# A change to a kernel

A Trainium2 kernel in raw Bass. Each change is traced through the code before it is run; then its result is given, and at the end why.

## The kernel

This version passes the check below. Parts that the changes do not touch are left out, as marked.

~~~python
import math
from contextlib import ExitStack
import concourse.bass as bass
from concourse import mybir
P = 128
ALU = mybir.AluOpType
ACT = mybir.ActivationFunctionType
AX = mybir.AxisListType
F32 = mybir.dt.float32
BF16 = mybir.dt.bfloat16
U8 = mybir.dt.uint8
I32 = mybir.dt.int32
LN_EPS = 1e-5
NORM_EPS = 1e-12
BALL_EPS = 1e-7
SLOPE = 0.2
MASKED = -9e15
def gnn_stack(nc, x_d, adj_d, Qw, Qb, Kw, Kb, Vw, Vb, a_rel, Pw, Pb, w_k, w_q, W2, a2, out_d):
    N, D = x_d.shape
    NT = N // P
    H = a_rel.shape[2]
    DM = Qw.shape[1]
    DC = DM // P
    REL = 2
    E = w_k.shape[1]
    HALF = 512
    TW = 2 * HALF
    NB = N // TW
    PARTS = 3
    DA = D + 1
    DX = D + 2
    RING = 16
    BLOCKS = N // HALF
    PER_HEAD = BLOCKS * NT
    PAIR = 2 * PER_HEAD
    SLOTS = 4
    NQ = 2 * REL * H
    ctx = ExitStack()
    with ctx:
        def sb(name, shape, dt=F32):
            return ctx.enter_context(nc.sbuf_tensor(name, shape, dt))
        big = sb("big", [P, NT * N])
        mask = sb("mask", [P, NT, N], U8)
        x = sb("x_nat", [P, NT, D])
        h = sb("h_nat", [P, NT, DX])
        hT = sb("hT", [P, N])
        work = sb("work", [P, NT, D])
        ident = sb("ident", [P, P])
        identb = sb("identb", [P, P], BF16)
        onesf = sb("onesf", [P, P])
        stat = sb("stat", [P, 8, NT])
        small = sb("small", [P, 64])
        op_l = sb("op_l", [P, 2, N], BF16)
        op_r = sb("op_r", [P, 2, N], BF16)
        wall = sb("wall", [DA, NQ])
        arel = sb("arel", [P, REL, 2 * DC, H])
        pb = sb("pb", [P, D])
        wkq = sb("wkq", [D, 2 * E])
# ... lines 59 to 63 left out
        def part(n, shape=None):
            v = big[:, at[0]:at[0] + n]
            at[0] += n
            return v
# ... lines 68 to 74 left out
        vp = part(NT * H * DA).rearrange("p (h t d) -> p h t d", h=H, t=NT)
        s_nat = part(NQ * NT).rearrange("p (q t) -> p q t", q=NQ)
        s_rem = part(NQ * NT).rearrange("p (q t) -> p q t", q=NQ)
        split = part(NQ * PARTS * NT // 2).bitcast(BF16).rearrange("p (q c t) -> p q c t", q=NQ, c=PARTS)
        splitT = part(NQ * PARTS * NT // 2).bitcast(BF16)
        m_nat = part(REL * H * NT).rearrange("p (q t) -> p q t", q=REL * H)
        m_tmp = part(REL * H * NT).rearrange("p (q t) -> p q t", q=REL * H)
        mT = part(P)
        wload = part(3 * DM).rearrange("p (w n) -> p w n", w=3)[0:DA, :, :]
        wT = part(3 * DC * DA).rearrange("p (w c n) -> p w c n", w=3, c=DC)
        pw = part(DC * D).rearrange("p (c n) -> p c n", c=DC)
        assert at[0] <= H * N
        adjb = ring.rearrange("p r n -> p (r n)").bitcast(BF16).rearrange("p (r n) -> p r n", n=N)
        NADJ = RING * HALF * 2 // N
        eT = big[:, :].rearrange("p (t n) -> p t n", t=NT)
        kqT = op_l[:, :, :].rearrange("p b n -> p (b n)").bitcast(F32)
        qT = op_r[:, :, :].rearrange("p b n -> p (b n)").bitcast(F32)
        y = sb("y_nat", [P, NT, D])
        yT = hT
        at[0] = 0
        lhs3 = part(N)
        rden = part(N)
        rdis = part(N)
        g3 = part(2 * NT * DX).rearrange("p (v t d) -> p v t d", v=2, t=NT)
        NW = 5
# ... lines 100 to 106 left out
        ps = ctx.enter_context(nc.psum_tensor("ps", [P, 8, HALF], F32))
        psb = ps[:, :, :].rearrange("p b n -> p (b n)").bitcast(BF16).rearrange("p (b n) -> p b n", b=8)
        split_d = nc.dram_tensor("split_scratch", [NQ, PARTS, N], BF16, kind="Internal").ap()
        split2_d = nc.dram_tensor("split2_scratch", [4, PARTS, N], BF16, kind="Internal").ap()
        m_d = nc.dram_tensor("max_scratch", [H, N], F32, kind="Internal").ap()
        m2_d = nc.dram_tensor("max2_scratch", [1, N], F32, kind="Internal").ap()
        vp_d = nc.dram_tensor("value_scratch", [H, P, NT * DA], F32, kind="Internal").ap()
# ... lines 114 to 123 left out
        s = {n: ctx.enter_context(nc.semaphore(n)) for n in names}
        adj_in = [ctx.enter_context(nc.semaphore(f"adj_in{n}")) for n in range(NADJ)]
        staged = [s["staged0"], s["staged1"]]
        STAGED = 16 * (4 * 2 + 2)
        def bc(v, n=D):
            return v.unsqueeze(2).to_broadcast([P, NT, n])
        def row_group(op, b, g, r0, n):
            return op[32 * g + r0:32 * g + r0 + n, b, :]
        block = ctx.enter_context(nc.Block())
        @block.sync
        def _(sp):
            def stage(b, sq, s2q, m_row, v_src):
                for g in range(4):
                    sp.dma_start(row_group(op_l, b, g, 0, PARTS), s2q(g // 2)).then_inc(staged[b], 16)
                    sp.dma_start(row_group(op_r, b, g, PARTS, PARTS), sq(g // 2)).then_inc(staged[b], 16)
                sp.dma_start(mrow[:, b, :], m_row.to_broadcast([P, N])).then_inc(staged[b], 16)
                sp.dma_start(vst[:, b, :, :].rearrange("p t d -> p (t d)"), v_src).then_inc(staged[b], 16)
# ... lines 141 to 152 left out
            with nc.allow_non_contiguous_dma(reason="128 values"):
                sp.dma_start(a12[:, :], a2.rearrange("(c p) o -> p (c o)", c=2)).then_inc(s["l12_in"], 16)
            sp.wait_ge(s["split_copied"], 1)
            for c in range(NQ * PARTS * NT // P):
                sp.dma_start(split_d.rearrange("q c (t n) -> (q c t) n", n=P)[c * P:(c + 1) * P, :],
                             splitT[:, c * P:(c + 1) * P]).then_inc(s["rows_out"], 16)
            sp.wait_ge(s["m_copied"], 1)
            sp.dma_start(m_d.rearrange("h (t n) -> (h t) n", n=P), mT[:, :]).then_inc(s["m_out"], 16)
            sp.wait_ge(s["vp_ones"], 1)
            sp.wait_ge(s["vp_read"], NT)
            sp.dma_start(vp_d.rearrange("h p n -> p h n"), vp.rearrange("p h t d -> p h (t d)"))\
                .then_inc(s["vp_out"], 16)
            sp.wait_ge(s["rows_out"], 16 * (NQ * PARTS * NT // P))
            sp.wait_ge(s["m_out"], 16)
            sp.wait_ge(s["vp_out"], 16)
            sp.wait_ge(s["ones"], 3)
            def stage_head(b, head):
                stage(b, lambda r: split_d[bass.ds(head + r * H, 1), :, :].rearrange("o c n -> (o c) n"),
                      lambda r: split_d[bass.ds(head + (REL + r) * H, 1), :, :].rearrange("o c n -> (o c) n"),
                      m_d[bass.ds(head, 1), :], vp_d[bass.ds(head, 1), :, :].rearrange("o p n -> (o p) n"))
            stage_head(0, 0)
            stage_head(1, 1)
            with sp.Fori(1, H // 2) as i:
                for b in range(2):
                    sp.wait_ge(s["acc_free"], i * (2 * BLOCKS) + (b - 1) * BLOCKS)
                    stage_head(b, i * 2 + b)
            sp.wait_ge(s["split_copied"], 2)
            sp.dma_start(split2_d.rearrange("q c (t n) -> (q c t) n", n=P)[0:96, :], splitT[0:96, 0:P])\
                .then_inc(s["rows_out"], 16)
            sp.dma_start(split2_d.rearrange("q c (t n) -> (q c t) n", n=P)[96:192, :], splitT[0:96, P:2 * P])\
                .then_inc(s["rows_out"], 16)
            sp.wait_ge(s["m_copied"], 2)
            sp.dma_start(m2_d.rearrange("h (t n) -> (h t) n", n=P), mT[0:NT, :]).then_inc(s["m_out"], 16)
# ... lines 186 to 188 left out
            for g in range(4):
                sp.dma_start(row_group(op_l, 0, g, 0, PARTS), split2_d[2 + g // 2, :, :]).then_inc(s["ops2"], 16)
                sp.dma_start(row_group(op_r, 0, g, PARTS, PARTS), split2_d[g // 2, :, :]).then_inc(s["ops2"], 16)
            sp.dma_start(mrow[:, 0, :], m2_d[0:1, :].to_broadcast([P, N])).then_inc(s["ops2"], 16)
            sp.wait_ge(s["x_ready"], 4)
            sp.dma_start(out_d.rearrange("(t p) d -> p t d", p=P), x[:, :, :]).then_inc(s["out_done"], 16)
            sp.wait_ge(s["out_done"], 16)
        TILES0 = H * PER_HEAD
        LAG_W, LAG_P = 5, 7
        @block.gpsimd
        def _(pool):
            for t in range(NADJ):
                pool.dma_start(adjb[:, t, :], adj_d[t * P:(t + 1) * P, :]).then_inc(adj_in[t], 16)
            pool.memset(ident[:, :], 0.0).then_inc(s["ids"], 1)
            pool.memset(identb[:, :], 0.0).then_inc(s["ids"], 1)
            pool.wait_ge(s["ids"], 2)
            for m in (ident, identb):
                pool.affine_select(out=m[:, :], in_=m[:, :], compare_op=ALU.not_equal, fill=1.0, base=0,
                                   pattern=[[-1, P]], channel_multiplier=1).then_inc(s["ids2"], 1)
            pool.memset(op_l[:, :, :], 1.0).then_inc(s["ones"], 1)
            pool.memset(op_r[:, :, :], 1.0).then_inc(s["ones"], 1)
            pool.memset(onesf[:, :], 1.0).then_inc(s["ones"], 1)
            for t in range(NADJ, NT):
                pool.wait_ge(s["adj_turned"], 2 * (t - NADJ) + 2)
                pool.dma_start(adjb[:, t % NADJ, :], adj_d[t * P:(t + 1) * P, :])\
                    .then_inc(adj_in[t % NADJ], 16)
            def shift(k, kk, b):
                i0 = kk // NT % BLOCKS * HALF
                pool.wait_ge(s["leaked"], k + 1)
                pool.tensor_tensor(ring[:, kk % RING, :], ring[:, kk % RING, :], mrow[:, b, i0:i0 + HALF],
                                   ALU.subtract).then_inc(s["shifted"], 1)
            with pool.Fori(0, H // 2) as i:
                for kk in range(PAIR):
                    shift(i * PAIR + kk, kk, kk // PER_HEAD)
            pool.wait_ge(s["big_bias"], 1)
            pool.wait_ge(s["e_products"], NB * NT)
            pool.memset(op_l[:, :, :], 1.0).then_inc(s["ones"], 1)
            pool.memset(op_r[:, :, :], 1.0).then_inc(s["ones"], 1)
            for kk in range(PER_HEAD):
                shift(TILES0 + kk, kk, 0)
            for k in range(NB * NT + 1):
                if k < NB * NT:
                    u = k % NW
                    pool.wait_ge(s["logs"], 2 * k + 2)
                    pool.tensor_tensor(wB[:, u, :], wB[:, u, :], wA[:, u, :], ALU.subtract).then_inc(s["ratio"], 1)
                if k >= 1:
                    u = (k - 1) % NW
                    pool.wait_ge(s["l2"], k)
                    pool.tensor_tensor(wD[:, u, :], wD[:, u, :], wC[:, u, :], ALU.subtract).then_inc(s["art"], 1)
        @block.vector
        def _(dve):
            chain = [0]
            def link(ins):
                chain[0] += 1
                ins.then_inc(s["dve_chain"], 1)
                dve.wait_ge(s["dve_chain"], chain[0])
            def ts(out, in_, s1, s2, o0, o1=None):
                if o1 is None:
                    return dve.tensor_scalar(out, in_, s1, None, o0)
                return dve.tensor_scalar(out, in_, s1, s2, o0, o1)
            def tt(out, a, b, op):
                return dve.tensor_tensor(out, a, b, op)
            roots = [0]
            def root(dst, var):
                ts(stat[:, 4, :], var, 1.0, None, ALU.mult).then_inc(s["ln_var"], 1)
                roots[0] += 1
                dve.wait_ge(s["ln_std"], roots[0])
                link(dve.reciprocal(stat[:, 6, :], stat[:, 5, :]))
                link(tt(stat[:, 6, :], stat[:, 6, :], var, ALU.mult))
                link(tt(stat[:, 6, :], stat[:, 6, :], stat[:, 5, :], ALU.add))
                link(ts(stat[:, 6, :], stat[:, 6, :], 0.5, None, ALU.mult))
                link(dve.reciprocal(dst, stat[:, 6, :]))
            def center(v):
                link(dve.reduce_sum(stat[:, 0, :], v, AX.X))
                link(ts(stat[:, 0, :], stat[:, 0, :], 1.0 / D, None, ALU.mult))
                link(tt(work[:, :, :], v, bc(stat[:, 0, :]), ALU.subtract))
            def sum_squares(dst, v, scratch):
                link(tt(scratch, v, v, ALU.mult))
                link(dve.reduce_sum(dst, scratch, AX.X))
            def layer_norm(last=True):
                center(x[:, :, :])
                sum_squares(stat[:, 1, :], work[:, :, :], h[:, :, 0:D])
                link(ts(stat[:, 1, :], stat[:, 1, :], 1.0 / D, LN_EPS, ALU.mult, ALU.add))
                root(stat[:, 2, :], stat[:, 1, :])
                link(tt(work[:, :, :], work[:, :, :], bc(stat[:, 2, :]), ALU.mult))
                r = ts(h[:, :, 0:D], work[:, :, :], 0.0, None, ALU.max)
                if last:
                    r.then_inc(s["h_ready"], 1)
                else:
                    link(r)
            def split3(src, rem, dst):
                link(dve.tensor_copy(dst[:, :, 0, :], src))
                link(tt(rem, src, dst[:, :, 0, :], ALU.subtract))
                link(dve.tensor_copy(dst[:, :, 1, :], rem))
                link(tt(rem, rem, dst[:, :, 1, :], ALU.subtract))
                dve.tensor_copy(dst[:, :, 2, :], rem).then_inc(s["split_ready"], 1)
            def copy_h(n, rows):
                dve.wait_ge(s["h_turned"], n)
                dve.tensor_copy(hT[0:rows, 0:N // 2], ps[0:rows, 0:2, :].rearrange("p b n -> p (b n)"))\
                    .then_inc(s["hT_ready"], 1)
# ... lines 289 to 298 left out
            dve.tensor_copy(wall[:, :], ps[0:DA, 7, 0:NQ]).then_inc(s["wall_ready"], 1)
# ... lines 300 to 307 left out
            RH = REL * H
# ... lines 309 to 316 left out
            link(tt(m_nat, m_nat, m_tmp, ALU.max))
            tt(m_tmp[:, 0:H, :], m_nat[:, 0:H, :], m_nat[:, H:RH, :], ALU.max).then_inc(s["m_ready"], 1)
            dve.wait_ge(s["split_turned"], 1)
            dve.tensor_copy(splitT[:, :], psb[:, 0:2, 0:NQ * PARTS * NT // 2].rearrange("p b n -> p b n"))\
                .then_inc(s["split_copied"], 1)
            dve.wait_ge(s["m_turned"], 1)
            dve.tensor_copy(mT[:, :], ps[:, 7, 0:P]).then_inc(s["m_copied"], 1)
            HB = NT // 2
            for t in range(NT):
                dve.wait_ge(s["adj_turned"], 2 * t + 1)
                dve.tensor_copy(mask[:, 0:HB, t * P:(t + 1) * P],
                                psb[:, 0 + 2 * (t % 2), :].rearrange("p (j n) -> p j n", n=P)).then_inc(s["adj_copied"], 1)
            def select(k, kk):
                jt, i0 = kk % NT, kk // NT % BLOCKS * HALF
                dve.wait_ge(s["scores"], k + 1)
                dve.sem_inc(s["scores_seen"], 1)
                dve.copy_predicated(ps[:, kk % SLOTS, :], mask[:, jt, i0:i0 + HALF], ps[:, 4 + kk % 2, :])\
                    .then_inc(s["selected"], 1)
            def leak(k, kk):
                r = ring[:, kk % RING, :]
                dve.wait_ge(s["relus"], k + 1)
                dve.scalar_tensor_tensor(r, ps[:, kk % SLOTS, :], SLOPE, r, ALU.mult, ALU.add)\
                    .then_inc(s["leaked"], 1)
            def take_sums(k, kk, head):
                blk = kk // NT
                dve.wait_ge(s["products"], k + 1)
                dst = outT[0:DA, bass.ds(head, 1), :] if not isinstance(head, int) else outT[0:DA, head:head + 1, :]
                i0 = blk % BLOCKS * HALF
                dve.tensor_copy(dst.rearrange("p o n -> p (o n)")[:, i0:i0 + HALF], ps[0:DA, 6 + blk % 2, :])\
                    .then_inc(s["acc_free"], 1)
            def tiles(base, n, head0, carried, drain):
                for kk in range(n + (LAG_P + 2 if drain else 0)):
                    if kk < n:
                        select(base + kk, kk)
                    if (kk >= 1 or carried) and kk - 1 < n:
                        leak(base + kk - 1, kk - 1)
                    e = kk - LAG_P - 1
                    if e % NT == NT - 1 and (e >= 0 or carried) and e < n:
                        take_sums(base + e, e, head0 + e // PER_HEAD)
            tiles(0, PAIR, 0, False, False)
            with dve.Fori(1, H // 2) as i:
                tiles(i * PAIR, PAIR, i * 2, True, False)
            tiles(TILES0, 0, H, True, True)
# ... lines 360 to 378 left out
            link(ts(stat[:, 2, :], stat[:, 2, :], 1.0 / NORM_EPS, None, ALU.min))
            tt(h[:, :, 0:D], work[:, :, :], bc(stat[:, 2, :]), ALU.mult).then_inc(s["h_ready"], 1)
            copy_h(2, DA)
            dve.wait_ge(s["kq_done"], 1)
            dve.tensor_copy(kqT[0:E, :], ps[0:E, 0:4, :].rearrange("p b n -> p (b n)")).then_inc(s["kq_ready"], 1)
            dve.wait_ge(s["kqn_done"], 1)
            kq = ps[:, 4, 0:NT * 2 * E]
            v = work[:, :, :].rearrange("p a d -> p (a d)")[:, 0:NT * 2 * E]
            link(dve.tensor_copy(v, kq))
            link(tt(v, v, v, ALU.mult))
            link(dve.reduce_sum(stat[:, 0:2, :].rearrange("p a t -> p (a t)"), v.rearrange("p (m e) -> p m e", e=E), AX.X))
            dve.reduce_max(small[:, 0:2], stat[:, 0:2, :].rearrange("p a t -> p (a t)").rearrange("p (t w) -> p w t", w=2),
                           AX.X).then_inc(s["mx_done"], 1)
            dve.wait_ge(s["big_ready"], 1)
            link(dve.reduce_max(small[0:1, 2:4], ps[0:1, 5, 0:2 * P].rearrange("p (w n) -> p w n", w=2), AX.X))
            tt(small[0:1, 4:5], small[0:1, 2:3], small[0:1, 3:4], ALU.mult).then_inc(s["big_b"], 1)
            dve.wait_ge(s["big_s"], 1)
            ts(small[:, 6:7], ps[:, 5, 2 * P:2 * P + 1], -1.0, None, ALU.mult).then_inc(s["big_bias"], 1)
            for k in range(NB * NT):
                jt, b = k // NB, k % NB
# ... lines 399 to 422 left out
            dve.tensor_copy(w2T[:, :], ps[0:D, 4, 0:D]).then_inc(s["w_copied"], 1)
            dve.wait_ge(s["wa_done"], 2)
            dve.tensor_copy(w2a[:, :], ps[0:D, 5, 0:2]).then_inc(s["wall_ready"], 1)
# ... lines 426 to 445 left out
            dve.tensor_copy(splitT[0:96, 0:2 * P], psb[0:96, 0, 0:2 * P]).then_inc(s["split_copied"], 1)
# ... lines 447 to 469 left out
            LO, HI = 2.0 * math.log(BALL_EPS), 2.0 * math.log(1.0 - 1e-5)
# ... lines 471 to 506 left out
            def dot(dst, a, b):
                link(tt(w3[:, :, :], a, b, ALU.mult))
                link(dve.reduce_sum(dst, w3[:, :, :], AX.X))
# ... lines 510 to 545 left out
        def _(act):
            def root(n):
                act.wait_ge(s["ln_var"], n)
                act.activation(stat[:, 5, :], stat[:, 4, :], ACT.Sqrt).then_inc(s["ln_std"], 1)
            def copy_h(n, rows):
                act.wait_ge(s["h_turned"], n)
                act.activation(hT[0:rows, N // 2:N], ps[0:rows, 2:4, :].rearrange("p b n -> p (b n)"), ACT.Copy)\
                    .then_inc(s["hT_ready"], 1)
            root(1)
            copy_h(1, DA)
            for t in range(NT):
                act.wait_ge(s["vp_done"], t + 1)
                act.activation(vp[:, :, t, 0:D], ps[:, 4 + t % 2, :].rearrange("p (h d) -> p h d", h=H), ACT.Copy)\
                    .then_inc(s["vp_read"], 1)
            HB = NT // 2
            for t in range(NT):
                act.wait_ge(s["adj_turned"], 2 * t + 2)
                act.activation(mask[:, HB:NT, t * P:(t + 1) * P],
                               psb[:, 1 + 2 * (t % 2), :].rearrange("p (j n) -> p j n", n=P), ACT.Copy)\
                    .then_inc(s["adj_copied_b"], 1)
            def tiles(base, n, carried, drain):
                for kk in range(n + (LAG_W if drain else 0)):
                    if kk < n:
                        k = base + kk
                        act.wait_ge(s["selected"], k + 1)
                        if kk >= RING or carried:
                            act.wait_ge(s["products"], k - RING + 1)
                        act.activation(ring[:, kk % RING, :], ps[:, kk % SLOTS, :], ACT.Relu, scale=1.0 - SLOPE)\
                            .then_inc(s["relus"], 1)
                    m = kk - LAG_W
                    if m >= 0 or carried:
                        act.wait_ge(s["shifted"], base + m + 1)
                        act.activation(ring[:, m % RING, :], ring[:, m % RING, :], ACT.Exp).then_inc(s["weights"], 1)
# ... lines 579 to 582 left out
            root(2)
            root(3)
            copy_h(2, DA)
            act.wait_ge(s["kq_t"], 1)
            act.activation(qT[0:E, :], ps[0:E, 4:8, :].rearrange("p b n -> p (b n)"), ACT.Copy).then_inc(s["kq_ready"], 1)
            act.wait_ge(s["big_b"], 1)
            act.activation(small[0:1, 5:6], small[0:1, 4:5], ACT.Sqrt, scale=1.0 / E).then_inc(s["big_b"], 1)
            act.wait_ge(s["big_bias"], 1)
            for k in range(NB * NT):
                jt, b, p2 = k // NB, k % NB, k % 2
# ... lines 593 to 636 left out
        def _(pe):
            def turn(dst_bank, src, rows, sem, n=NT):
                for t in range(n):
                    r = pe.transpose(ps[0:rows, dst_bank + t // 4, t % 4 * P:(t % 4 + 1) * P], src(t), ident[:, :])
                r.then_inc(sem, 1)
# ... lines 642 to 644 left out
                for c in range(DC):
                    r = pe.transpose(ps[:, 4 + n, c * P:c * P + DA], wload[:, n, c * P:(c + 1) * P], ident[0:DA, 0:DA])
            r.then_inc(s["w_turned"], 1)
            pe.wait_ge(s["h_ready"], 1)
            turn(0, lambda t: h[:, t, 0:DA], DA, s["h_turned"])
            pe.wait_ge(s["w_copied"], 1)
            pe.wait_ge(s["a_in"], 16 * 3)
            for n in range(2):
                for r in range(REL):
                    for c in range(DC):
                        o = (n * REL + r) * H
                        m = pe.matmul(ps[0:DA, 7, o:o + H], wT[:, n, c, :], arel[:, r, n * DC + c, :],
                                      start=(c == 0), stop=(c == DC - 1))
            m.then_inc(s["wa_done"], 1)
            for hh in range(H):
                c, p0 = hh // 2, hh % 2 * D
                m = pe.matmul(ps[0:DA, 5 + hh % 2, c * D:(c + 1) * D], wT[p0:p0 + D, 2, c, :], pw[p0:p0 + D, c, :],
                              start=True, stop=True)
            m.then_inc(s["vw_done"], 1)
            pe.wait_ge(s["hT_ready"], 2)
            pe.wait_ge(s["wall_ready"], 1)
            for t in range(NT):
                m = pe.matmul(ps[:, 4, t * NQ:(t + 1) * NQ], hT[0:DA, t * P:(t + 1) * P], wall[:, :], start=True, stop=True)
            m.then_inc(s["s_done"], 1)
            RH = REL * H
            pe.wait_ge(s["mx_done"], 1)
            pe.transpose(ps[0:RH, 7, 0:P], small[:, 0:RH], ident[:, :]).then_inc(s["mx_read"], 1)
            pe.wait_ge(s["mxrow"], 1)
            pe.wait_ge(s["ones"], 3)
            pe.matmul(ps[:, 7, P:P + RH], onesf[0:RH, :], small[0:RH, 24:24 + RH], start=True, stop=True)\
                .then_inc(s["mxb"], 1)
            pe.wait_ge(s["split_ready"], 1)
            flat = split.rearrange("p q c t -> p (q c t)")
            nblk = NQ * PARTS * NT // P
            for c in range(nblk):
                o = c % (nblk // 2) * P
                r = pe.transpose(psb[:, c // (nblk // 2), o:o + P], flat[:, c * P:(c + 1) * P], identb[:, :])
            r.then_inc(s["split_turned"], 1)
            pe.wait_ge(s["m_ready"], 1)
            pe.transpose(ps[:, 7, 0:P], m_tmp[:, 0:H, :].rearrange("p h t -> p (h t)"), ident[:, :]).then_inc(s["m_turned"], 1)
            pe.wait_ge(s["vw_ready"], 1)
            for t in range(NT):
                if t >= 2:
                    pe.wait_ge(s["vp_read"], t - 1)
                pe.matmul(ps[:, 4 + t % 2, :], hT[0:DA, t * P:(t + 1) * P], wload[:, 2, :], start=True, stop=True)\
                    .then_inc(s["vp_done"], 1)
            HB = NT // 2
            pe.wait_ge(s["split_copied"], 1)
            for t in range(NT):
                pe.wait_ge(adj_in[t % NADJ], 16 * (t // NADJ + 1))
                if t >= 2:
                    pe.wait_ge(s["adj_copied"], t - 1)
                    pe.wait_ge(s["adj_copied_b"], t - 1)
                for w in range(2):
                    for j in range(HB):
                        r = pe.transpose(psb[:, w + 2 * (t % 2), j * P:(j + 1) * P],
                                         adjb[:, t % NADJ, (w * HB + j) * P:(w * HB + j + 1) * P], identb[:, :])
                    r.then_inc(s["adj_turned"], 1)
            def score(k, kk, carried):
                jt, i0, b = kk % NT, kk // NT % BLOCKS * HALF, kk // PER_HEAD
                if kk >= SLOTS or carried:
                    pe.wait_ge(s["leaked"], k - SLOTS + 1)
                if kk >= 2 or carried:
                    pe.wait_ge(s["selected"], k - 1)
                for r, bank in ((0, kk % SLOTS), (1, 4 + kk % 2)):
                    p0 = 32 * (2 * r + kk % 2)
                    m = pe.matmul(ps[:, bank, :], op_l[p0:p0 + 2 * PARTS, b, jt * P:(jt + 1) * P],
                                  op_r[p0:p0 + 2 * PARTS, b, i0:i0 + HALF], start=True, stop=True)
                m.then_inc(s["scores"], 1)
            def aggregate(k, kk, acc, carried):
                jt, blk, b = kk % NT, kk // NT, kk // PER_HEAD
                pe.wait_ge(s["weights"], k + 1)
                if jt == 0 and (blk >= 2 or carried):
                    pe.wait_ge(s["acc_free"], acc + blk - 1)
                pe.matmul(ps[0:DA, 6 + blk % 2, :], vst[:, b, jt, :], ring[:, kk % RING, :],
                          start=(jt == 0), stop=(jt == NT - 1)).then_inc(s["products"], 1)
            def tiles(base, n, step, acc, carried, drain):
                for kk in range(n + (LAG_P if drain else 0)):
                    if kk < n:
                        if kk % PER_HEAD == 0 and step is not None:
                            pe.wait_ge(staged[kk // PER_HEAD], (step + 1) * STAGED)
                        score(base + kk, kk, carried)
                    mm = kk - LAG_P
                    if mm >= 0:
                        aggregate(base + mm, mm, acc, carried)
                    elif carried:
                        aggregate(base + mm, mm + PAIR, acc - 2 * BLOCKS, carried)
            pe.wait_ge(s["adj_copied"], NT)
            pe.wait_ge(s["adj_copied_b"], NT)
            pe.wait_ge(s["m_copied"], 1)
            tiles(0, PAIR, 0, 0, False, False)
            with pe.Fori(1, H // 2) as i:
# ... lines 737 to 739 left out
            for t in range(NT):
# ... lines 741 to 745 left out
                r.then_inc(s["out_turned"], 1)
            pe.wait_ge(s["h_ready"], 2)
            turn(0, lambda t: h[:, t, 0:DA], DA, s["h_turned"])
            pe.wait_ge(s["hT_ready"], 4)
            for w, sem in ((1, s["kq_t"]), (0, s["kq_done"])):
                for c in range(4):
                    m = pe.matmul(ps[0:E, 4 * w + c, :], wkq[:, w * E:(w + 1) * E], hT[0:D, c * HALF:(c + 1) * HALF],
                                  start=True, stop=True)
                m.then_inc(sem, 1)
            pe.wait_ge(s["kq_ready"], 2)
            for t in range(NT):
                m = pe.matmul(ps[:, 4, t * 2 * E:(t + 1) * 2 * E], hT[0:D, t * P:(t + 1) * P], wkq[:, :], start=True, stop=True)
            m.then_inc(s["kqn_done"], 1)
            pe.wait_ge(s["mx_done"], 2)
            for w in range(2):
                r = pe.transpose(ps[0:1, 5, w * P:(w + 1) * P], small[:, w:w + 1], ident[:, :])
            r.then_inc(s["big_ready"], 1)
            pe.wait_ge(s["big_b"], 2)
            pe.matmul(ps[:, 5, 2 * P:2 * P + 1], onesf[0:1, :], small[0:1, 5:6], start=True, stop=True).then_inc(s["big_s"], 1)
            pe.wait_ge(s["big_bias"], 1)
            for k in range(NB * NT + 3):
                if k < NB * NT:
                    jt, b, p2 = k // NB, k % NB, k % 2
                    if k >= 2:
                        pe.wait_ge(s["e_exp"], k - 1)
                    for w in range(2):
                        m = pe.matmul(ps[:, 2 * p2 + w, :], qT[0:E, jt * P:(jt + 1) * P],
                                      kqT[0:E, b * TW + w * HALF:b * TW + (w + 1) * HALF], start=True, stop=True)
                    m.then_inc(s["e_scores"], 1)
                if k >= 3:
                    mm = k - 3
# ... lines 777 to 782 left out
            def turn_y(n, rows):
                pe.wait_ge(s["y_read"], 2 * n + 2)
                for t in range(NT):
                    r = pe.transpose(ps[:, t // 4, t % 4 * P:t % 4 * P + rows], yT[0:rows, t * P:(t + 1) * P],
                                     ident[0:rows, 0:rows])
                r.then_inc(s["y_turned"], 1)
# ... lines 789 to 862 left out
_INS = ['x', 'adj', 'L0_gnn_Qw', 'L0_gnn_Qb', 'L0_gnn_Kw', 'L0_gnn_Kb', 'L0_gnn_Vw', 'L0_gnn_Vb', 'L0_gnn_a',
        'L0_gnn_Pw', 'L0_gnn_Pb', 'L1_gnn_w_k', 'L1_gnn_w_q', 'L2_gnn_W', 'L2_gnn_a']
def kernel(**inputs):
# ... lines 866 to 871 left out
    for name in _INS:
        a = _np.ascontiguousarray(inputs[name])
        arrays[f"in_{name}_dram"] = a
        args.append(nc.dram_tensor(f"in_{name}_dram", a.shape, _mybir.dt.from_np(a.dtype), kind="ExternalInput").ap())
    out = nc.dram_tensor("out_dram", inputs["x"].shape, _mybir.dt.float32, kind="ExternalOutput").ap()
# ... lines 877 to 880 left out
~~~

## The check

Each version is built for the chip and then run in the instruction-level simulator with its race detector on. The run must end, and the outputs must be finite and agree with the reference within bounds. A version can fail by a data race, a semaphore race, a deadlock, NaN or inf, wrong values, a read of memory that it has not written, or a refusal by the build. The simulator fills memory that was never written with NaN and refuses most reads of bytes that still belong to an earlier tile.

## Change 1, to the kernel above

~~~diff
--- before.py
+++ after.py
@@ -87,9 +87,16 @@
         adjb = ring.rearrange("p r n -> p (r n)").bitcast(BF16).rearrange("p (r n) -> p r n", n=N)
         NADJ = RING * HALF * 2 // N
         eT = big[:, :].rearrange("p (t n) -> p t n", t=NT)
-        kqT = op_l[:, :, :].rearrange("p b n -> p (b n)").bitcast(F32)
-        qT = op_r[:, :, :].rearrange("p b n -> p (b n)").bitcast(F32)
+        Q_PART, K_PART = (0, 1, 0, 2, 0, 1), (0, 0, 1, 0, 2, 1)
+        ER = len(Q_PART) * E
+        qT, kT = op_l[:, 0, :], op_r[:, 0, :]
         y = sb("y_nat", [P, NT, D])
+        wflat = work[:, :, :].rearrange("p t d -> p (t d)")
+        KQ = NT * 2 * E
+        kq, kq_rem = wflat[:, 0:KQ], wflat[:, KQ:2 * KQ]
+        kq_part = wflat[:, 2 * KQ:2 * KQ + 3 * KQ // 2].bitcast(BF16).rearrange("p (c n) -> p c n", c=PARTS)
+        kq_slot = y[:, :, :].rearrange("p t d -> p (t d)")[:, 0:NT * ER].bitcast(BF16)\
+            .rearrange("p (w t e) -> p w t e", w=2, t=NT)
         yT = hT
         at[0] = 0
         lhs3 = part(N)
@@ -158,24 +165,28 @@
                              splitT[:, c * P:(c + 1) * P]).then_inc(s["rows_out"], 16)
             sp.wait_ge(s["m_copied"], 1)
             sp.dma_start(m_d.rearrange("h (t n) -> (h t) n", n=P), mT[:, :]).then_inc(s["m_out"], 16)
+            sp.wait_ge(s["rows_out"], 16 * (NQ * PARTS * NT // P))
+            sp.wait_ge(s["m_out"], 16)
+            sp.wait_ge(s["ones"], 3)
+            def stage_head(b, head, v_src):
+                stage(b, lambda r: split_d[bass.ds(head + r * H, 1), :, :].rearrange("o c n -> (o c) n"),
+                      lambda r: split_d[bass.ds(head + (REL + r) * H, 1), :, :].rearrange("o c n -> (o c) n"),
+                      m_d[bass.ds(head, 1), :], v_src)
+            def values(head):
+                return vp[:, head, :, :].rearrange("p t d -> p (t d)")
             sp.wait_ge(s["vp_ones"], 1)
             sp.wait_ge(s["vp_read"], NT)
-            sp.dma_start(vp_d.rearrange("h p n -> p h n"), vp.rearrange("p h t d -> p h (t d)"))\
-                .then_inc(s["vp_out"], 16)
-            sp.wait_ge(s["rows_out"], 16 * (NQ * PARTS * NT // P))
-            sp.wait_ge(s["m_out"], 16)
-            sp.wait_ge(s["vp_out"], 16)
-            sp.wait_ge(s["ones"], 3)
-            def stage_head(b, head):
-                stage(b, lambda r: split_d[bass.ds(head + r * H, 1), :, :].rearrange("o c n -> (o c) n"),
-                      lambda r: split_d[bass.ds(head + (REL + r) * H, 1), :, :].rearrange("o c n -> (o c) n"),
-                      m_d[bass.ds(head, 1), :], vp_d[bass.ds(head, 1), :, :].rearrange("o p n -> (o p) n"))
-            stage_head(0, 0)
-            stage_head(1, 1)
+            sp.wait_ge(s["adj_copied"], NT // 2)
+            sp.wait_ge(s["adj_copied_b"], 2 * NT - NT // 2)
+            stage_head(0, 0, values(0))
+            stage_head(1, 1, values(1))
+            for head in range(2, H):
+                sp.dma_start(vp_d[head, :, :], values(head)).then_inc(s["vp_out"], 16)
+            sp.wait_ge(s["vp_out"], 16 * (H - 2))
             with sp.Fori(1, H // 2) as i:
                 for b in range(2):
                     sp.wait_ge(s["acc_free"], i * (2 * BLOCKS) + (b - 1) * BLOCKS)
-                    stage_head(b, i * 2 + b)
+                    stage_head(b, i * 2 + b, vp_d[bass.ds(i * 2 + b, 1), :, :].rearrange("o p n -> (o p) n"))
             sp.wait_ge(s["split_copied"], 2)
             sp.dma_start(split2_d.rearrange("q c (t n) -> (q c t) n", n=P)[0:96, :], splitT[0:96, 0:P])\
                 .then_inc(s["rows_out"], 16)
@@ -194,6 +205,11 @@
             sp.dma_start(out_d.rearrange("(t p) d -> p t d", p=P), x[:, :, :]).then_inc(s["out_done"], 16)
             sp.wait_ge(s["out_done"], 16)
         TILES0 = H * PER_HEAD
+        ADJ_FIRST = 3
+        PROLOGUE = ([("adj", t) for t in range(ADJ_FIRST)] + [("hT", 0)]
+                    + [("value", 0), ("value", 1), ("adj", 3), ("value", 2), ("value", 3), ("adj", 4), ("value", 4),
+                       ("adj", 5), ("max", 0), ("value", 5), ("max", 1), ("value", 6), ("max", 2), ("value", 7)]
+                    + [x for t in range(6, NT) for x in ([("value", t + 2)] if t + 2 < NT else []) + [("adj", t)]])
         LAG_W, LAG_P = 5, 7
         @block.gpsimd
         def _(pool):
@@ -209,7 +225,7 @@
             pool.memset(op_r[:, :, :], 1.0).then_inc(s["ones"], 1)
             pool.memset(onesf[:, :], 1.0).then_inc(s["ones"], 1)
             for t in range(NADJ, NT):
-                pool.wait_ge(s["adj_turned"], 2 * (t - NADJ) + 2)
+                pool.wait_ge(s["adj_turned"], 2 * (t - NADJ + 1))
                 pool.dma_start(adjb[:, t % NADJ, :], adj_d[t * P:(t + 1) * P, :])\
                     .then_inc(adj_in[t % NADJ], 16)
             def shift(k, kk, b):
@@ -317,15 +333,15 @@
             link(tt(m_nat, m_nat, m_tmp, ALU.max))
             tt(m_tmp[:, 0:H, :], m_nat[:, 0:H, :], m_nat[:, H:RH, :], ALU.max).then_inc(s["m_ready"], 1)
             dve.wait_ge(s["split_turned"], 1)
-            dve.tensor_copy(splitT[:, :], psb[:, 0:2, 0:NQ * PARTS * NT // 2].rearrange("p b n -> p b n"))\
-                .then_inc(s["split_copied"], 1)
+            dve.tensor_copy(splitT[:, 0:2 * HALF], psb[:, 4, :])
+            dve.tensor_copy(splitT[:, 2 * HALF:], psb[:, 7, HALF:]).then_inc(s["split_copied"], 1)
             dve.wait_ge(s["m_turned"], 1)
             dve.tensor_copy(mT[:, :], ps[:, 7, 0:P]).then_inc(s["m_copied"], 1)
             HB = NT // 2
-            for t in range(NT):
+            for t in range(NT // 2, NT):
                 dve.wait_ge(s["adj_turned"], 2 * t + 1)
                 dve.tensor_copy(mask[:, 0:HB, t * P:(t + 1) * P],
-                                psb[:, 0 + 2 * (t % 2), :].rearrange("p (j n) -> p j n", n=P)).then_inc(s["adj_copied"], 1)
+                                psb[:, 2 * (t % 2), :].rearrange("p (j n) -> p j n", n=P)).then_inc(s["adj_copied"], 1)
             def select(k, kk):
                 jt, i0 = kk % NT, kk // NT % BLOCKS * HALF
                 dve.wait_ge(s["scores"], k + 1)
@@ -353,6 +369,9 @@
                     e = kk - LAG_P - 1
                     if e % NT == NT - 1 and (e >= 0 or carried) and e < n:
                         take_sums(base + e, e, head0 + e // PER_HEAD)
+            dve.wait_ge(s["vp_out"], 16 * (H - 2))
+            dve.wait_ge(staged[1], STAGED)
+            dve.wait_ge(staged[0], STAGED)
             tiles(0, PAIR, 0, False, False)
             with dve.Fori(1, H // 2) as i:
                 tiles(i * PAIR, PAIR, i * 2, True, False)
@@ -379,16 +398,24 @@
             link(ts(stat[:, 2, :], stat[:, 2, :], 1.0 / NORM_EPS, None, ALU.min))
             tt(h[:, :, 0:D], work[:, :, :], bc(stat[:, 2, :]), ALU.mult).then_inc(s["h_ready"], 1)
             copy_h(2, DA)
-            dve.wait_ge(s["kq_done"], 1)
-            dve.tensor_copy(kqT[0:E, :], ps[0:E, 0:4, :].rearrange("p b n -> p (b n)")).then_inc(s["kq_ready"], 1)
             dve.wait_ge(s["kqn_done"], 1)
-            kq = ps[:, 4, 0:NT * 2 * E]
-            v = work[:, :, :].rearrange("p a d -> p (a d)")[:, 0:NT * 2 * E]
-            link(dve.tensor_copy(v, kq))
-            link(tt(v, v, v, ALU.mult))
-            link(dve.reduce_sum(stat[:, 0:2, :].rearrange("p a t -> p (a t)"), v.rearrange("p (m e) -> p m e", e=E), AX.X))
+            link(dve.tensor_copy(kq, ps[:, 4, 0:KQ]))
+            link(dve.tensor_copy(kq_part[:, 0, :], kq))
+            link(tt(kq_rem, kq, kq_part[:, 0, :], ALU.subtract))
+            link(dve.tensor_copy(kq_part[:, 1, :], kq_rem))
+            link(tt(kq_rem, kq_rem, kq_part[:, 1, :], ALU.subtract))
+            link(dve.tensor_copy(kq_part[:, 2, :], kq_rem))
+            for w, parts in ((1, Q_PART), (0, K_PART)):
+                for n, c in enumerate(parts):
+                    r = dve.tensor_copy(kq_slot[:, w, :, n * E:(n + 1) * E],
+                                        kq_part[:, c, :].rearrange("p (t e) -> p t e", t=NT)[:, :, w * E:(w + 1) * E])
+            r.then_inc(s["kq_done"], 1)
+            link(tt(kq_rem, kq, kq, ALU.mult))
+            link(dve.reduce_sum(stat[:, 0:2, :].rearrange("p a t -> p (a t)"), kq_rem.rearrange("p (m e) -> p m e", e=E), AX.X))
             dve.reduce_max(small[:, 0:2], stat[:, 0:2, :].rearrange("p a t -> p (a t)").rearrange("p (t w) -> p w t", w=2),
                            AX.X).then_inc(s["mx_done"], 1)
+            dve.wait_ge(s["kq_t"], 1)
+            dve.tensor_copy(qT[0:ER, :].rearrange("p (b n) -> p b n", b=2), psb[0:ER, 0:2, :]).then_inc(s["kq_ready"], 1)
             dve.wait_ge(s["big_ready"], 1)
             link(dve.reduce_max(small[0:1, 2:4], ps[0:1, 5, 0:2 * P].rearrange("p (w n) -> p w n", w=2), AX.X))
             tt(small[0:1, 4:5], small[0:1, 2:3], small[0:1, 3:4], ALU.mult).then_inc(s["big_b"], 1)
@@ -551,18 +578,26 @@
                 act.wait_ge(s["h_turned"], n)
                 act.activation(hT[0:rows, N // 2:N], ps[0:rows, 2:4, :].rearrange("p b n -> p (b n)"), ACT.Copy)\
                     .then_inc(s["hT_ready"], 1)
-            root(1)
-            copy_h(1, DA)
-            for t in range(NT):
+            HB = NT // 2
+            def adj_out(t, w):
+                act.wait_ge(s["adj_turned"], 2 * t + w + 1)
+                act.activation(mask[:, w * HB:(w + 1) * HB, t * P:(t + 1) * P],
+                               psb[:, (2 * (t % 2) if t >= ADJ_FIRST else 2) + w, :].rearrange("p (j n) -> p j n", n=P),
+                               ACT.Copy).then_inc(s["adj_copied_b"], 1)
+            def value_out(t):
                 act.wait_ge(s["vp_done"], t + 1)
-                act.activation(vp[:, :, t, 0:D], ps[:, 4 + t % 2, :].rearrange("p (h d) -> p h d", h=H), ACT.Copy)\
+                act.activation(vp[:, :, t, 0:D], ps[:, 5 + t % 2, :].rearrange("p (h d) -> p h d", h=H), ACT.Copy)\
                     .then_inc(s["vp_read"], 1)
-            HB = NT // 2
-            for t in range(NT):
-                act.wait_ge(s["adj_turned"], 2 * t + 2)
-                act.activation(mask[:, HB:NT, t * P:(t + 1) * P],
-                               psb[:, 1 + 2 * (t % 2), :].rearrange("p (j n) -> p j n", n=P), ACT.Copy)\
-                    .then_inc(s["adj_copied_b"], 1)
+            for kind, t in PROLOGUE:
+                if kind == "adj":
+                    for w in range(2):
+                        if w or t < NT // 2:
+                            adj_out(t, w)
+                elif kind == "value":
+                    value_out(t)
+                elif kind == "hT":
+                    root(1)
+                    copy_h(1, DA)
             def tiles(base, n, carried, drain):
                 for kk in range(n + (LAG_W if drain else 0)):
                     if kk < n:
@@ -583,8 +618,9 @@
             root(2)
             root(3)
             copy_h(2, DA)
-            act.wait_ge(s["kq_t"], 1)
-            act.activation(qT[0:E, :], ps[0:E, 4:8, :].rearrange("p b n -> p (b n)"), ACT.Copy).then_inc(s["kq_ready"], 1)
+            act.wait_ge(s["kq_t"], 2)
+            act.activation(kT[0:ER, :].rearrange("p (b n) -> p b n", b=2), psb[0:ER, 2:4, :], ACT.Copy)\
+                .then_inc(s["kq_ready"], 1)
             act.wait_ge(s["big_b"], 1)
             act.activation(small[0:1, 5:6], small[0:1, 4:5], ACT.Sqrt, scale=1.0 / E).then_inc(s["big_b"], 1)
             act.wait_ge(s["big_bias"], 1)
@@ -645,61 +681,82 @@
                 for c in range(DC):
                     r = pe.transpose(ps[:, 4 + n, c * P:c * P + DA], wload[:, n, c * P:(c + 1) * P], ident[0:DA, 0:DA])
             r.then_inc(s["w_turned"], 1)
-            pe.wait_ge(s["h_ready"], 1)
-            turn(0, lambda t: h[:, t, 0:DA], DA, s["h_turned"])
-            pe.wait_ge(s["w_copied"], 1)
-            pe.wait_ge(s["a_in"], 16 * 3)
-            for n in range(2):
-                for r in range(REL):
-                    for c in range(DC):
-                        o = (n * REL + r) * H
-                        m = pe.matmul(ps[0:DA, 7, o:o + H], wT[:, n, c, :], arel[:, r, n * DC + c, :],
-                                      start=(c == 0), stop=(c == DC - 1))
-            m.then_inc(s["wa_done"], 1)
-            for hh in range(H):
-                c, p0 = hh // 2, hh % 2 * D
-                m = pe.matmul(ps[0:DA, 5 + hh % 2, c * D:(c + 1) * D], wT[p0:p0 + D, 2, c, :], pw[p0:p0 + D, c, :],
-                              start=True, stop=True)
-            m.then_inc(s["vw_done"], 1)
-            pe.wait_ge(s["hT_ready"], 2)
-            pe.wait_ge(s["wall_ready"], 1)
-            for t in range(NT):
-                m = pe.matmul(ps[:, 4, t * NQ:(t + 1) * NQ], hT[0:DA, t * P:(t + 1) * P], wall[:, :], start=True, stop=True)
-            m.then_inc(s["s_done"], 1)
             RH = REL * H
-            pe.wait_ge(s["mx_done"], 1)
-            pe.transpose(ps[0:RH, 7, 0:P], small[:, 0:RH], ident[:, :]).then_inc(s["mx_read"], 1)
-            pe.wait_ge(s["mxrow"], 1)
-            pe.wait_ge(s["ones"], 3)
-            pe.matmul(ps[:, 7, P:P + RH], onesf[0:RH, :], small[0:RH, 24:24 + RH], start=True, stop=True)\
-                .then_inc(s["mxb"], 1)
-            pe.wait_ge(s["split_ready"], 1)
-            flat = split.rearrange("p q c t -> p (q c t)")
+            HB = NT // 2
             nblk = NQ * PARTS * NT // P
-            for c in range(nblk):
-                o = c % (nblk // 2) * P
-                r = pe.transpose(psb[:, c // (nblk // 2), o:o + P], flat[:, c * P:(c + 1) * P], identb[:, :])
-            r.then_inc(s["split_turned"], 1)
-            pe.wait_ge(s["m_ready"], 1)
-            pe.transpose(ps[:, 7, 0:P], m_tmp[:, 0:H, :].rearrange("p h t -> p (h t)"), ident[:, :]).then_inc(s["m_turned"], 1)
-            pe.wait_ge(s["vw_ready"], 1)
-            for t in range(NT):
+            def adj_in_rows(t):
+                pe.wait_ge(adj_in[t % NADJ], 16 * (t // NADJ + 1))
+                before = t - 1 if t <= ADJ_FIRST else t - 2
+                if t == ADJ_FIRST + 1:
+                    before = t - 2
+                if before >= 0:
+                    pe.wait_ge(s["adj_copied_b"], min(2 * (before + 1), HB + before + 1))
+                    if before >= HB:
+                        pe.wait_ge(s["adj_copied"], before + 1 - HB)
+                for w in range(2):
+                    bank = (2 * (t % 2) if t >= ADJ_FIRST else 2) + w
+                    for j in range(HB):
+                        r = pe.transpose(psb[:, bank, j * P:(j + 1) * P],
+                                         adjb[:, t % NADJ, (w * HB + j) * P:(w * HB + j + 1) * P], identb[:, :])
+                    r.then_inc(s["adj_turned"], 1)
+            def features():
+                pe.wait_ge(s["h_ready"], 1)
+                pe.wait_ge(s["adj_copied_b"], 2 * ADJ_FIRST)
+                turn(0, lambda t: h[:, t, 0:DA], DA, s["h_turned"])
+                pe.wait_ge(s["w_copied"], 1)
+                pe.wait_ge(s["a_in"], 16 * 3)
+                for n in range(2):
+                    for r in range(REL):
+                        for c in range(DC):
+                            o = (n * REL + r) * H
+                            m = pe.matmul(ps[0:DA, 7, o:o + H], wT[:, n, c, :], arel[:, r, n * DC + c, :],
+                                          start=(c == 0), stop=(c == DC - 1))
+                m.then_inc(s["wa_done"], 1)
+                for hh in range(H):
+                    c, p0 = hh // 2, hh % 2 * D
+                    m = pe.matmul(ps[0:DA, 5 + hh % 2, c * D:(c + 1) * D], wT[p0:p0 + D, 2, c, :], pw[p0:p0 + D, c, :],
+                                  start=True, stop=True)
+                m.then_inc(s["vw_done"], 1)
+                pe.wait_ge(s["hT_ready"], 2)
+                pe.wait_ge(s["wall_ready"], 1)
+                for t in range(NT):
+                    m = pe.matmul(ps[:, 4, t * NQ:(t + 1) * NQ], hT[0:DA, t * P:(t + 1) * P], wall[:, :],
+                                  start=True, stop=True)
+                m.then_inc(s["s_done"], 1)
+            def value_rows(t):
+                pe.wait_ge(s["vw_ready"], 1)
                 if t >= 2:
                     pe.wait_ge(s["vp_read"], t - 1)
-                pe.matmul(ps[:, 4 + t % 2, :], hT[0:DA, t * P:(t + 1) * P], wload[:, 2, :], start=True, stop=True)\
+                pe.matmul(ps[:, 5 + t % 2, :], hT[0:DA, t * P:(t + 1) * P], wload[:, 2, :], start=True, stop=True)\
                     .then_inc(s["vp_done"], 1)
-            HB = NT // 2
-            pe.wait_ge(s["split_copied"], 1)
-            for t in range(NT):
-                pe.wait_ge(adj_in[t % NADJ], 16 * (t // NADJ + 1))
-                if t >= 2:
-                    pe.wait_ge(s["adj_copied"], t - 1)
-                    pe.wait_ge(s["adj_copied_b"], t - 1)
-                for w in range(2):
-                    for j in range(HB):
-                        r = pe.transpose(psb[:, w + 2 * (t % 2), j * P:(j + 1) * P],
-                                         adjb[:, t % NADJ, (w * HB + j) * P:(w * HB + j + 1) * P], identb[:, :])
-                    r.then_inc(s["adj_turned"], 1)
+            def maxima(step):
+                if step == 0:
+                    pe.wait_ge(s["mx_done"], 1)
+                    pe.transpose(ps[0:RH, 7, 0:P], small[:, 0:RH], ident[:, :]).then_inc(s["mx_read"], 1)
+                elif step == 1:
+                    pe.wait_ge(s["mxrow"], 1)
+                    pe.wait_ge(s["ones"], 3)
+                    pe.matmul(ps[:, 7, P:P + RH], onesf[0:RH, :], small[0:RH, 24:24 + RH], start=True, stop=True)\
+                        .then_inc(s["mxb"], 1)
+                else:
+                    pe.wait_ge(s["m_ready"], 1)
+                    pe.wait_ge(s["split_ready"], 1)
+                    flat = split.rearrange("p q c t -> p (q c t)")
+                    for c in range(nblk):
+                        bank, o = (4, c * P) if c < 8 else (7, HALF + (c - 8) * P)
+                        r = pe.transpose(psb[:, bank, o:o + P], flat[:, c * P:(c + 1) * P], identb[:, :])
+                    r.then_inc(s["split_turned"], 1)
+                    pe.transpose(ps[:, 7, 0:P], m_tmp[:, 0:H, :].rearrange("p h t -> p (h t)"), ident[:, :])\
+                        .then_inc(s["m_turned"], 1)
+            for kind, t in PROLOGUE:
+                if kind == "adj":
+                    adj_in_rows(t)
+                elif kind == "value":
+                    value_rows(t)
+                elif kind == "max":
+                    maxima(t)
+                else:
+                    features()
             def score(k, kk, carried):
                 jt, i0, b = kk % NT, kk // NT % BLOCKS * HALF, kk // PER_HEAD
                 if kk >= SLOTS or carried:
@@ -729,8 +786,8 @@
                         aggregate(base + mm, mm, acc, carried)
                     elif carried:
                         aggregate(base + mm, mm + PAIR, acc - 2 * BLOCKS, carried)
-            pe.wait_ge(s["adj_copied"], NT)
-            pe.wait_ge(s["adj_copied_b"], NT)
+            pe.wait_ge(s["adj_copied"], NT - HB)
+            pe.wait_ge(s["adj_copied_b"], NT + HB)
             pe.wait_ge(s["m_copied"], 1)
             tiles(0, PAIR, 0, 0, False, False)
             with pe.Fori(1, H // 2) as i:
@@ -747,30 +804,29 @@
             pe.wait_ge(s["h_ready"], 2)
             turn(0, lambda t: h[:, t, 0:DA], DA, s["h_turned"])
             pe.wait_ge(s["hT_ready"], 4)
-            for w, sem in ((1, s["kq_t"]), (0, s["kq_done"])):
-                for c in range(4):
-                    m = pe.matmul(ps[0:E, 4 * w + c, :], wkq[:, w * E:(w + 1) * E], hT[0:D, c * HALF:(c + 1) * HALF],
-                                  start=True, stop=True)
-                m.then_inc(sem, 1)
-            pe.wait_ge(s["kq_ready"], 2)
             for t in range(NT):
                 m = pe.matmul(ps[:, 4, t * 2 * E:(t + 1) * 2 * E], hT[0:D, t * P:(t + 1) * P], wkq[:, :], start=True, stop=True)
             m.then_inc(s["kqn_done"], 1)
+            pe.wait_ge(s["kq_done"], 1)
+            for bank, w in ((0, 1), (2, 0)):
+                for t in range(NT):
+                    r = pe.transpose(psb[0:ER, bank + t // 8, t % 8 * P:(t % 8 + 1) * P], kq_slot[:, w, t, :], identb[:, :])
+                r.then_inc(s["kq_t"], 1)
             pe.wait_ge(s["mx_done"], 2)
             for w in range(2):
                 r = pe.transpose(ps[0:1, 5, w * P:(w + 1) * P], small[:, w:w + 1], ident[:, :])
             r.then_inc(s["big_ready"], 1)
             pe.wait_ge(s["big_b"], 2)
             pe.matmul(ps[:, 5, 2 * P:2 * P + 1], onesf[0:1, :], small[0:1, 5:6], start=True, stop=True).then_inc(s["big_s"], 1)
-            pe.wait_ge(s["big_bias"], 1)
+            pe.wait_ge(s["kq_ready"], 2)
             for k in range(NB * NT + 3):
                 if k < NB * NT:
                     jt, b, p2 = k // NB, k % NB, k % 2
                     if k >= 2:
                         pe.wait_ge(s["e_exp"], k - 1)
                     for w in range(2):
-                        m = pe.matmul(ps[:, 2 * p2 + w, :], qT[0:E, jt * P:(jt + 1) * P],
-                                      kqT[0:E, b * TW + w * HALF:b * TW + (w + 1) * HALF], start=True, stop=True)
+                        m = pe.matmul(ps[:, 2 * p2 + w, :], qT[0:ER, jt * P:(jt + 1) * P],
+                                      kT[0:ER, b * TW + w * HALF:b * TW + (w + 1) * HALF], start=True, stop=True)
                     m.then_inc(s["e_scores"], 1)
                 if k >= 3:
                     mm = k - 3
~~~

### Trace

1. Hunks, in order.
- Views: `qT`, `kT` become bf16 halves of `op_l`, `op_r`. `kq`, `kq_rem`, `kq_part` lie in `work`; `kq_slot` lies in `y`.
- SP: heads 0 and 1 are staged straight from `vp`, after new waits on `adj_copied` and `adj_copied_b`; heads 2 and up go to `vp_d` later.
- `PROLOGUE` interleaves adj, hT, value and max steps.
- Pool: the `adj_turned` wait is rewritten.
- DVE: `splitT` comes from banks 4 and 7; mask copies run for t = 8..15; new waits on `vp_out`, `staged`; k/q split into parts.
- ACT: `adj_out`, `value_out` (banks 5, 6); `kT` copy waits `kq_t` 2.
- PE: `adj_in_rows`, `features`, `value_rows`, `maxima`; new final counts; slot transposes; the `big_bias` wait becomes `kq_ready` 2.

2. Sizes. `turn` fills four banks of 512 columns, so N = 2048, NT = 16, HB = 8, NADJ = 16·512·2/2048 = 8. `mT` of P rows holds H·NT, so H = 8, NQ = 32, nblk = 12. `(h d)` over 512 columns gives D = 64. NT·2·E fits one bank, so E ≤ 16; at E = 16, ER = 96 and KQ = 512.

3. Does `kq_part` fit in `work`? `work` is `[P, NT, D]` = 1024 floats per partition. At E = 16 the slice is `wflat[:, 1024:1792]`, wholly past the end. The value of E comes from the inputs and is not printed. At E = 8, KQ = 256 and the slice is 512:896, which fits; `kq_slot` needs NT·ER = 768 of the 1024 in `y`. At E = 16 `kq_slot` would need 1536. So E = 16 stops the build and E ≤ 8 fits. Both new slices fit at E = 8; the printed lines do not settle the value.

4. Pool wait: 2(t − NADJ + 1) equals 2(t − NADJ) + 2. Unchanged.

5. `adj_copied_b` counts. ACT increments twice per tile for t < 8 and once afterwards, giving min(2(b+1), 8+b+1) after tile b; total 24 = NT + HB. DVE total is 8 = NT − HB. Tiles 0..2 use banks 2, 3 and each waits for the previous tile. Tile 3 uses banks 2, 3 and waits 6. Tile 4 uses banks 0, 1 and waits 6. Tile 10 waits 17 and `adj_copied` 1. Tile 15 waits 22 and 6. All counts agree.

6. Tiles 0..2 against the weight transposes: those use banks 4..6, so they are disjoint. `features` overwrites banks 0..3 after `adj_copied_b` 6. Tile 3 overwrites banks 2, 3, which ACT `copy_h` read; PE has passed `hT_ready` 2 inside `features`, and this covers banks 0, 1 for tile 4 too.

7. Value banks 5, 6 held the `vw_done` products. `value_rows` waits `vw_ready` 1, whose increment is left out. Reuse is closed by `vp_read` t − 1. Bank 4 now keeps the `s_done` scores alone.

8. Banks 7 and 4 in `maxima`. Step 0 waits `mx_done`, step 1 `mxrow`, both as before. Step 2 waits `m_ready` and `split_ready`, so DVE has finished with bank 4 and with the broadcast at `ps[:, 7, 128:144]`, provided those reads (left out) feed these results. Then PE issues eight transposes into `psb[:, 4, 0:1024]` and four into `psb[:, 7, 512:1024]`, the last with `r.then_inc(s["split_turned"], 1)`. Directly afterwards, with no wait, it issues `pe.transpose(ps[:, 7, 0:P], m_tmp...)` with `m_turned`.

9. Is the DVE read of bank 7 ordered with that last transpose? DVE runs `wait_ge(s["split_turned"], 1)`, copies `psb[:, 4, :]`, copies `psb[:, 7, HALF:]`, and only then waits `m_turned`. `split_turned` fires before the `m_tmp` transpose completes. PE does not wait `split_copied` before the transpose. So the PE write to bank 7, bytes 0..511, all 128 partitions, and the DVE read of bank 7, bytes 1024..2047, all partitions, have no semaphore path in either direction. The bytes are disjoint, but the Trainium skill, page "PSUM — Partial Sum Buffer", states that two engines in one bank and quadrant collide even at different addresses. In the passing code the split used banks 0 and 1, so this pair is new. The intervening bank 4 copy makes true overlap in time unlikely, but gives no ordering. This is an unordered bank conflict present on every schedule.

10. Deadlock in the prologue? SP sends `vp` after `adj_copied` 8. DVE's mask copies need `split_turned` and `m_turned`, issued at ("max", 2), before PE tile 10 waits `adj_copied` 1. ACT's `root(1)` now follows three adj tiles, which need the Pool loads and identities. Pool reloads slot t % 8 after tile t − 8 is turned. No cycle shows.

11. `vp` lies in `big`, as `outT` presumably does (left out). DVE waits `vp_out` 96 and both `staged` at 160 before its first `take_sums`. Can a second staging disturb the `staged` wait? It follows `acc_free`, which DVE raises later, so the wait is met by one set of increments. SP waits `vp_out` 96 before reading `vp_d`.

12. K/q stage. The twelve `kq_slot` copies read `kq_part` after the last `link`, and write disjoint columns; only the last increments `kq_done`, on a queue the PSUM page calls strict FIFO. `tt(kq_rem, kq, kq)` overwrites `kq_rem` after its linked reader. Transposes overwrite banks 0..3 after `hT_ready` 4. DVE reads banks 0, 1 after `kq_t` 1 while PE writes banks 2, 3; ACT reads those after `kq_t` 2. Bank 5 is separate. Each transpose writes 128 aligned bf16 elements, a legal form.

13. Removed wait `big_bias` on PE. The e-score matmuls use banks 0..3, freed by `kq_ready` 2, while DVE reads bank 5. ACT still waits `big_bias` before its exponentials. The product matmuls are left out; they follow ACT's results. Pool's memsets of `op_l`, `op_r` wait `e_products`.

14. Values. The pairs (0,0), (1,0), (0,1), (2,0), (0,2), (1,1) give the product to about 24 bits. `splitT` columns 0..1023 and 1024..1535 match blocks 0..7 and 8..11.

15. Weighing. The size question of step 3 would stop the build only at E = 16, a value not printed. The unordered pair of step 9 on bank 7 stands in printed lines and is met in the prologue, before the k/q stage. It goes unreported only if the detector compares bytes rather than banks. The forecast is a data race in PSUM bank 7 between the `m_tmp` transpose and the DVE copy of `psb[:, 7, HALF:]`.

Verdict before the run: it fails with a data race (chance of passing: 27 in 100).

### Result

The version failed with a data race.

~~~text
PsumBankConflict: PSUM bank conflict (core 0): DVE READ(ps) and the earlier PE WRITE(ps) both use PSUM bank 7, partitions 0-31, and nothing orders them: the earlier instruction is PE instruction #186 and engine DVE is only synchronized with PE instructions through #185.
Prior Instruction I-6754 :  PE Matmult out=[dt.float32@ps_set+3584:[[4096, 128], [1, 128]]] in=[dt.float32@ident_set:[[128, 128], [1, 128]], dt.float32@big_set+11136:[[32768, 128], [1, 128]]] start_tensor_calc=True stop_tensor_calc=True is_transpose=True tile_size=(128, 128) tile_position=(0, 0)  update:S[m_turned]++1
Current Instruction I-1124 : DVE TensorCopy out=[dt.bfloat16@big_set+21248:[[65536, 128], [1, 512]]] in=[dt.bfloat16@ps_set+7680:[[8192, 128], [1, 512]]]  update:S[split_copied]++1
~~~

## Trying a fix

Step 9 found this fault. The Prior Instruction, PE #186 at `ps_set+3584` (7·512), is the `m_turned` transpose; the Current one, DVE at `ps_set+7680` (7·1024+512), is the second `splitT` copy. DVE knows PE only through #185. PE must await `split_copied`.

~~~diff
--- before.py
+++ after.py
@@ -747,4 +747,5 @@
                         r = pe.transpose(psb[:, bank, o:o + P], flat[:, c * P:(c + 1) * P], identb[:, :])
                     r.then_inc(s["split_turned"], 1)
+                    pe.wait_ge(s["split_copied"], 1)
                     pe.transpose(ps[:, 7, 0:P], m_tmp[:, 0:H, :].rearrange("p h t -> p (h t)"), ident[:, :])\
                         .then_inc(s["m_turned"], 1)
~~~

`split_copied` rises on the later of two in-order DVE copies, so both banks are read before PE writes bank 7 again. DVE needs only `split_turned` for them, so no cycle arises; its second increment comes after `m_turned`, hence after this wait. The main risk is a fault hidden behind this one: the staging counts, the mask banks or the k/q stage, whose surroundings are partly left out. Chance of passing: 83 in 100.

The patched version passed the check.

The pass confirms that the conflict on bank 7 was the only fault the check reports; the patched version was not run on a chip. The patch cures it, and gives up the overlap of the `m_tmp` transpose with DVE's two `splitT` copies. "PE must await `split_copied`" is too strong: any order between the two accesses, or a separate bank, would do. Issuing the `m_tmp` transpose before the split transposes would also do: `split_turned` would then order it before DVE's read.

## Why change 1 failed

The rule comes from the Trainium skill, page "PSUM — Partial Sum Buffer", and the message applies it: two engines in one bank and quadrant collide even at different addresses. The passing kernel has the same `m_tmp` transpose, but its split was read from banks 0 and 1.

On a chip, an overlap would raise `PSUM_COLLISION` and can give the reader wrong data. Whether the two overlap in time is not run; the bank 4 copy comes between them.

The trace in hindsight. Step 9 decided it, and it holds.

The doubt in step 3 is settled: the version built and ran, so `kq_part` and `kq_slot` fit. Step 15 is too narrow in saying that only `E` = 16 would stop the build: `kq_part` ends at column 112·E of 1024, so every `E` above 9 is excluded. The doubt in step 15 is settled too: for this PE write and this DVE read in PSUM, the detector compares banks, not bytes.

Step 7 is wrong that bank 4 keeps the `s_done` scores alone: the weight transposes use it earlier, and the first eight split transposes of step 8 use it later.

Steps 2 and 3 inferred sizes that are not printed. Steps 7, 8, 11 and 13 rested on left-out lines. The patched version leaves those places unchanged, apart from the added wait in the `maxima` lines of step 8, and its pass supports them in the simulator only.

To carry over. When a change moves a PE result into a PSUM bank that already has another use, list every PE write to that bank issued after the increment that the reader waits on. Each such write must be ordered with the read by bank and quadrant, even when the columns are disjoint. The same holds for any two of PE, ACT and DVE that use one bank and quadrant, reads included.
